# A change to a kernel

A Trainium2 kernel in raw Bass. Each change is traced through the code before it is run; then its result is given, and at the end why.

## The inputs

From the reference program:

~~~python
kernel_name = 'mk_adaln_attn_ffn_d1_seqx_r8_e46ab3'
~~~

The reference program's inputs, by name, type and shape:

~~~text
x: float32 [32, 32, 512]
itok_B_0_15: int32 [32]
L0_cond_weights: float32 [16, 32, 32]
L0_attn_wq: float32 [512, 4096]
L0_attn_wk: float32 [512, 1024]
L0_attn_wv: float32 [512, 1024]
L0_attn_wo: float32 [4096, 512]
L0_cond2_weights: float32 [16, 32, 32]
L0_ffn_qweight: float32 [512, 512]
L0_ffn_weight_scale: float32 []
L0_ffn_bias: float32 [512]
~~~

## The kernel

This version passes the check below. Parts that the changes do not touch are left out, as marked.

~~~python
from contextlib import ExitStack
import numpy as np
import concourse.bass as bass
from concourse import mybir
F32 = mybir.dt.float32
F32R = mybir.dt.float32r
BF16 = mybir.dt.bfloat16
I32 = mybir.dt.int32
ALU = mybir.AluOpType
ACT = mybir.ActivationFunctionType
AX_X = mybir.AxisListType.X
P = 128
BATCH, T, HID = 32, 32, 512
HEADS, KV, HD = 32, 8, 128
CONDS = 16
REP = HEADS // KV
ROWS = BATCH * T
TILES = ROWS // P
BPT = P // T
KC = HID // P
HALF = ROWS // 2
TPU = TILES // 2
BPU = HALF // T
ITEMS = 1 + REP
SCALE = 1.0 / float(np.sqrt(HD))
MASKED = -1.0e30
FP8_MAX = 448.0
EXP_BITS = 0x7F800000
HALF_BIT = 0x00400000
SHIFT = float(2 ** 20)
LEAST = 1.5 * 2.0 ** 14
C_COS, C_SIN, C_SVAL, C_CSEL, C_BLOCK, C_IDENT, C_TRI, C_ONE = 0, 32, 64, 68, 100, 104, 232, 360
C_WIDTH = C_ONE + P
V_LATE = 4
BY_POOL = (1, 3)
ITEM_BANK = [0, 1, 2, 0, 1]
def constant_table():
    theta, factor, hi_ff, lo_ff, orig_max = 500000.0, 8.0, 4.0, 1.0, 1024
    inv = 1.0 / theta ** (np.arange(0, HD, 2, dtype=np.float64) / HD)
    wavelen = 2.0 * np.pi / inv
    low_wl, high_wl = orig_max / lo_ff, orig_max / hi_ff
    smooth = (orig_max / wavelen - lo_ff) / (hi_ff - lo_ff)
    scaled = np.where(wavelen > low_wl, inv / factor, inv)
    mid = (wavelen <= low_wl) & (wavelen >= high_wl)
    scaled = np.where(mid, (1 - smooth) * inv / factor + smooth * inv, scaled).astype(np.float32)
    freqs = np.arange(T, dtype=np.float32)[:, None] * scaled[None, :]
    emb = np.concatenate([freqs, freqs], axis=-1)
    sign = np.where(np.arange(HD) < HD // 2, -1.0, 1.0).astype(np.float32)
    part = np.arange(P)
    table = np.zeros((P, C_WIDTH), np.float32)
    table[:, C_COS:C_COS + T] = np.cos(emb).T
    table[:, C_SIN:C_SIN + T] = np.sin(emb).T * sign[:, None]
    table[:, C_SVAL:C_SVAL + 4] = (P // T) * np.arange(4)[None, :] + part[:, None] // T
    table[:, C_CSEL:C_CSEL + T] = part[:, None] % T == np.arange(T)[None, :]
    table[:, C_BLOCK:C_BLOCK + 4] = part[:, None] // T == np.arange(4)[None, :]
    table[:, C_IDENT:C_IDENT + P] = np.eye(P)
    table[:T, C_TRI:C_TRI + P] = np.where(part[None, :] % T > np.arange(T)[:, None], MASKED, 0.0)
    table[0, C_ONE:C_ONE + P] = 1.0
    return table
def build(nc, x, itok, cond_w, wq, wk, wv, wo, cond2_w, qweight, w_scale, bias, consts, out):
    with ExitStack() as ctx:
        def sb(name, shape, dt=F32):
            return ctx.enter_context(nc.sbuf_tensor(name, shape, dt))
        def sem(name):
            return ctx.enter_context(nc.semaphore(name))
        cst = sb("cst", [P, C_WIDTH])
        ident_bf = sb("ident_bf", [P, P], BF16)
# ... lines 68 to 75 left out
        wk_hi = sb("wk_hi", [P, KC, HD], F32R)
        wk_lo = sb("wk_lo", [P, KC, HD], F32R)
# ... lines 78 to 80 left out
        raw_k = sb("raw_k", [P, KC, HD])
# ... lines 82 to 84 left out
        q_rot = sb("q_rot", [P, REP, HALF])
        k_rot = sb("k_rot", [P, HALF])
        q_cos = [sb(f"q_cos{i}", [P, HALF]) for i in range(2)]
# ... lines 88 to 96 left out
        v_hi = sb("v_hi", [P, TPU, HD], F32R)
        v_lo = sb("v_lo", [P, TPU, HD], F32R)
        wbd2 = sb("wbd2", [P, TILES, BPT, T])
        tok_i = sb("tok_i", [P, BATCH], I32)
        tok_f = sb("tok_f", [P, BATCH])
        tok_eq = sb("tok_eq", [P, 4, BATCH])
        wT = sb("wT", [P, KC, HID], BF16)
        wsc = sb("wsc", [P, 1])
        y_max = sb("y_max", [P, TILES])
        f_max = sb("f_max", [P, TILES])
        col = sb("col", [P, 12])
        row = sb("row", [1, 4])
        ones_r = sb("ones_r", [1, P], F32R)
        bank = [ctx.enter_context(nc.psum_tensor(f"bank{i}", [P, 512], F32)) for i in range(8)]
        q_ps = bank[0:3]
        s_ps = bank[3]
        o_ps = bank[4:6]
        w_ps = bank[6:8]
        sel_ps = [s_ps, o_ps[0]]
        dma_const, dma_x, dma_cond, dma_wv, dma_ffn = (sem(n) for n in ("dma_const", "dma_x0", "dma_cond", "dma_wv", "dma_ffn"))
        dma_x = [dma_x] + [sem(f"dma_x{i}") for i in range(1, TILES // 2)]
        dma_qk, dma_o, dma_out = sem("dma_qk"), sem("dma_o"), sem("dma_out")
        const_done = sem("const_done")
        tok_step, wc_step, sel_lhs, sel_lhs_pool = sem("tok_step"), sem("wc_step"), sem("sel_lhs"), sem("sel_lhs_pool")
        sel_mm, wbd_done = sem("sel_mm"), sem("wbd_done")
        h_mm, h_hi_done, h_lo_done = sem("h_mm"), sem("h_hi_done"), sem("h_lo_done")
        wv_hi_done, wv_lo_done, v_mm, v_copied = sem("wv_hi_done"), sem("wv_lo_done"), sem("v_mm"), sem("v_copied")
        w8_scaled, w8_step, wT_mm, wT_done = sem("w8_scaled"), sem("w8_step"), sem("wT_mm"), sem("wT_done")
        qk_hi_done, qk_lo_done, wo_hi_done, wo_lo_done = (sem(n) for n in ("qk_hi_done", "qk_lo_done", "wo_hi_done", "wo_lo_done"))
# ... lines 126 to 128 left out
        pv_mm, o_hi_done, o_lo_done, wo_mm, acc_done = (sem(n) for n in ("pv_mm", "o_hi_done", "o_lo_done", "wo_mm", "acc_done"))
        y_mm, y_copied, y_amax, tail_mm, tail_vec = (sem(n) for n in ("y_mm", "y_copied", "y_amax", "tail_mm", "tail_vec"))
        y_div_done, y_exp_done, y8_magic, y8_sum, y8_done = (
            sem(n) for n in ("y_div_done", "y_exp_done", "y8_magic", "y8_sum", "y8_done"))
        bias_step, bias_done, bias_hi_done = (sem(n) for n in ("bias_step", "bias_done", "bias_hi_done"))
        f_mm, f_amax, f_kept, f_step, f_div_done, f_clip, f_back, result, result_pool = (
            sem(n) for n in ("f_mm", "f_amax", "f_kept", "f_step", "f_div_done", "f_clip", "f_back", "result", "result_pool"))
# ... lines 136 to 151 left out
                    for a in (q_cos[0][:], q_cos[1][:], flat(s_nat), flat(s_exp))]
        wc_rest = k_rot[:, 256:512].rearrange("p (k n) -> p k n", k=4)
        wc_part = [flat(p_tr).bitcast(BF16)[:, i * 256:(i + 1) * 256].rearrange("p (k n) -> p k n", k=4)
                   for i in range(3)]
        wbd1 = [a[:].rearrange("p (t b d) -> p t b d", t=TPU, b=BPT) for a in q_swap]
        wcond = k_rot[:, 0:4 * 2 * T].rearrange("p (k n) -> p k n", k=4)
        w8 = lambda c: q_cos[c // 2][:].bitcast(BF16)[:, (c % 2) * HID:(c % 2 + 1) * HID]
        y8 = q_rot[:].bitcast(BF16).rearrange("p h (a n) -> p (h a) n", a=2)
        bias_row = raw_k[0:1].rearrange("p c n -> p (c n)")
        bias_sc = k_rot[0:1, :]
        bias_hi = wk_hi[0:1].rearrange("p c n -> p (c n)")
        bias_lo = wk_lo[0:1].rearrange("p c n -> p (c n)")
        y_div = lambda t: v_all[:, t, 0:HID]
        y_exp = lambda t: v_all[:, t, HID:2 * HID]
        f_div = lambda t: v_all[:, t, HID:2 * HID]
        f_keep = v_all[:, 0, 0:HID]
        by_t = lambda a: a.rearrange("p (b t) -> p b t", t=T)
        y_t = lambda t: (raw_q if t < TPU else raw_o)[:, t % TPU, :]
        y_sum = [flat(p_tr), flat(s_nat)]
        tmp_scaled = [s_nat[:].rearrange("p a t -> p (a t)"), s_exp[:].rearrange("p a t -> p (a t)")]
        tmp_sum = p_tr[:].rearrange("p a t -> p (a t)")
        def select_pair(eng, i):
            eq_b = tok_eq[:, :, 2 * i * BPT:2 * (i + 1) * BPT].unsqueeze(3).broadcast_to([P, 4, 2 * BPT, T])
            return eng.tensor_tensor(selector[i], eq_b, csel_b, ALU.mult)
        block = ctx.enter_context(nc.Block())
        @block.sync
        def _(sp):
            sp.dma_start(tok_i[:], itok.unsqueeze(0).broadcast_to([P, BATCH])).then_inc(dma_cond, 16)
            sp.dma_start(wcond[:, :, 0:T], cond_v).then_inc(dma_cond, 16)
            sp.dma_start(wcond[:, :, T:2 * T], cond2_v).then_inc(dma_cond, 16)
            sp.dma_start(cst[:], consts).then_inc(dma_const, 16)
            sp.dma_start(wsc[:], w_scale.broadcast_to([P, 1])).then_inc(dma_cond, 16)
            for t in range(0, TILES, 2):
                sp.dma_start(xacc[:, t:t + 2, :], x_rows[t:t + 2].rearrange("t p h -> p t h")).then_inc(dma_x[t // 2], 16)
                if t == 2:
                    sp.dma_start(raw_o[:], wv_v[:, :, 0:512]).then_inc(dma_wv, 16)
            sp.wait_ge(dma_wv, 16)
            sp.dma_start(raw_q[:], wv_v[:, :, 512:1024]).then_inc(dma_wv, 16)
            sp.dma_start(raw_k[:], wk_v[:, :, 0:HD]).then_inc(dma_qk, 16)
            sp.dma_start(q_rot[:], qw_v).then_inc(dma_ffn, 16)
            def load_weights(g):
                if isinstance(g, int) and g == 0:
                    sp.wait_ge(wv_lo_done, 2 * KC)
                else:
                    sp.wait_ge(qk_lo_done, g * ITEMS)
                    sp.dma_start(raw_k[:], wk_v[:, :, bass.ds(g * HD, HD)]).then_inc(dma_qk, 16)
                sp.dma_start(raw_q[:], wq_v[:, :, bass.ds(g * REP * HD, REP * HD)]).then_inc(dma_qk, 16)
                if not (isinstance(g, int) and g == 0):
                    sp.wait_ge(wo_lo_done, g * REP)
                sp.dma_start(raw_o[:], wo_v[:, bass.ds(g * REP, REP), :]).then_inc(dma_o, 16)
            load_weights(0)
            with sp.Fori(1, KV) as g:
                load_weights(g)
            sp.wait_ge(qk_lo_done, KV * ITEMS)
            sp.dma_start(bias_row, bias.unsqueeze(0)).then_inc(dma_ffn, 16)
            for t in range(TILES):
                if t in BY_POOL:
                    sp.wait_ge(result_pool, BY_POOL.index(t) + 1)
                else:
                    sp.wait_ge(result, t + 1 - sum(p < t for p in BY_POOL))
                sp.dma_start(out_rows[t], xacc[:, t, :]).then_inc(dma_out, 16)
            sp.wait_ge(dma_out, 16 * TILES)
        @block.gpsimd
        def _(pool):
            pool.memset(ones_r[:].bitcast(F32), 1.0)
            pool.memset(pb_hi[:].bitcast(F32), 0.0)
            pool.memset(pb_lo[:].bitcast(F32), 0.0).then_inc(const_done, 1)
            def qk_lo(g):
                for k in range(ITEMS):
                    pool.wait_ge(qk_hi_done, g * ITEMS + k + 1)
                    raw, hi, lo = ((raw_k[:], wk_hi[:], wk_lo[:]) if k == 0 else
                                   (w[:, :, (k - 1) * HD:k * HD] for w in (raw_q, wq_hi, wq_lo)))
                    pool.tensor_tensor(lo, raw, hi.bitcast(F32), ALU.subtract).then_inc(qk_lo_done, 1)
            def wo_lo_split(g, heads):
                for h in heads:
                    pool.wait_ge(wo_hi_done, g * REP + h + 1)
                    pool.tensor_tensor(wo_lo[:, h, :], raw_o[:, h, :], wo_hi[:, h, :].bitcast(F32),
                                       ALU.subtract).then_inc(wo_lo_done, 1)
            def v_low(g, r):
                u = 2 * g + r
                pool.wait_ge(v_hi_done, u + 1)
                pool.tensor_tensor(v_lo[:], v_all[:, r * TPU:(r + 1) * TPU, bass.ds(g * HD, HD)],
                                   v_hi[:].bitcast(F32), ALU.subtract).then_inc(v_lo_done, 1)
            def rope_add(g, r, k):
                n = 2 * ITEMS * g + ITEMS * r + k
                b = (ITEMS * r + k) % 2
                pool.wait_ge(rope_mul, n + 1)
                if not (isinstance(g, int) and 2 * g + r == 0):
                    pool.wait_ge(scores_mm, 2 * g + r)
                else:
                    pool.wait_ge(wT_done, 1)
                dst = k_rot[:] if k == 0 else q_rot[:, k - 1, :]
                pool.tensor_tensor(dst, q_cos[b][:], q_swap[b][:], ALU.add).then_inc(rope_done, 1)
            pool.wait_ge(tok_step, 2)
            for i in (0, 2):
                select_pair(pool, i).then_inc(sel_lhs_pool, 1)
            for c in range(2 * KC):
                raw, hi, lo = ((raw_o, wo_hi, wo_lo) if c < KC else (raw_q, o_hi, o_lo))
                pool.wait_ge(wv_hi_done, c + 1)
                pool.tensor_tensor(lo[:, c % KC, :], raw[:, c % KC, :], hi[:, c % KC, :].bitcast(F32),
                                   ALU.subtract).then_inc(wv_lo_done, 1)
            qk_lo(0)
            wo_lo_split(0, range(REP))
            def stage(cur, split_wo=None, split_qk=None):
                if split_wo is not None:
                    wo_lo_split(split_wo, range(0, 2))
                rope_add(*cur, 0)
                if split_wo is not None:
                    wo_lo_split(split_wo, range(2, 4))
                for k in range(1, ITEMS):
                    rope_add(*cur, k)
                if split_qk is not None:
                    qk_lo(split_qk)
                v_low(*cur)
# ... lines 266 to 276 left out
        def _(act):
# ... lines 278 to 348 left out
            def o_high(g, r, j):
                u = 2 * g + r
                act.wait_ge(pv_mm, TPU * u + j + 1)
                if not (isinstance(g, int) and u == 0):
                    act.wait_ge(wo_mm, TPU * u - TPU + j + 1)
                elif j == 0:
                    act.wait_ge(v_mm, 2 * TILES)
                act.activation(o_hi[:, j, :], o_ps[j % 2][:], ACT.Copy).then_inc(o_hi_done, 1)
            qk_high(0, range(ITEMS))
            wo_high(0, range(REP))
            def stage(cur, last, split_wo=None, split_qk=None):
                if split_wo is not None:
                    wo_high(split_wo, range(0, 2))
                swap(*cur, 0)
                if split_wo is not None:
                    wo_high(split_wo, range(2, 4))
                swap(*cur, 1)
                swap(*cur, 2)
                swap(*cur, 3)
                if last is not None:
                    o_high(*last, 0)
                    o_high(*last, 1)
                swap(*cur, 4)
                if split_qk is not None:
                    qk_high(split_qk, range(0, 2))
                if last is not None:
                    o_high(*last, 2)
                if split_qk is not None:
                    qk_high(split_qk, range(2, 4))
                if last is not None:
                    o_high(*last, 3)
                if split_qk is not None:
                    qk_high(split_qk, range(4, 5))
                if last is not None:
                    v_high(*cur)
                exponent(*cur)
                p_high(*cur)
                if last is None:
                    v_high(*cur)
# ... lines 388 to 393 left out
            stage((KV - 1, 1), (KV - 1, 0), split_wo=KV - 1)
            def y_copy(t):
                act.wait_ge(y_mm, t + 1)
                if t == 0:
                    act.wait_ge(qk_lo_done, KV * ITEMS)
                    act.wait_ge(wo_lo_done, KV * REP)
                act.activation(y_t(t), q_ps[t % 3][:], ACT.Copy).then_inc(y_copied, 1)
            last = (KV - 1, 1)
            for t in range(TPU - 1):
                y_copy(t)
            o_high(*last, 0)
            o_high(*last, 1)
            y_copy(TPU - 1)
            o_high(*last, 2)
            y_copy(TPU)
            o_high(*last, 3)
            for t in range(TPU + 1, TILES):
                y_copy(t)
            for t in range(TILES):
                if t == 0:
                    act.wait_ge(tail_vec, 4)
                act.activation(y_div(t), y_t(t), ACT.Copy, scale=col[:, 1:2]).then_inc(y_div_done, 1)
                if t == 1:
                    act.wait_ge(tail_vec, 5)
                if t > 0:
                    act.activation(y_exp(t), y_t(t), ACT.Copy, scale=col[:, 2:3]).then_inc(y_exp_done, 1)
                if t == 1:
                    act.wait_ge(bias_done, 1)
                    act.activation(bias_hi, bias_sc, ACT.Copy).then_inc(bias_hi_done, 1)
            act.wait_ge(f_amax, 1)
            act.activation(f_keep, bank[0][:], ACT.Copy).then_inc(f_kept, 1)
            act.wait_ge(tail_vec, 10)
            def f_divide(t):
                act.activation(f_div(t), f_keep if t == 0 else bank[t][:], ACT.Copy,
                               scale=col[:, 9:10]).then_inc(f_div_done, 1)
            for t in range(TILES):
                f_divide(t)
                if t - 1 in BY_POOL:
                    act.wait_ge(f_clip, t)
                    act.activation(f_div(t - 1), f_div(t - 1), ACT.Copy, scale=col[:, 7:8]).then_inc(f_back, 1)
        @block.tensor
        def _(pe):
            pe.wait_ge(wc_step, 5)
            for t in range(TILES):
                pe.wait_ge(sel_lhs if t // 2 % 2 else sel_lhs_pool, t // 4 + 1)
                for k in range(4):
                    for i in range(3):
# ... lines 441 to 443 left out
                if t % TPU == TPU - 1:
                    mm.then_inc(sel_mm, 1)
            for t in range(TILES):
                pe.wait_ge(wbd_done, 1 if t < TPU else 3)
                pe.wait_ge(dma_x[t // 2], 16)
                if t >= 3:
                    pe.wait_ge(h_lo_done, t - 2)
                for c in range(KC):
                    mm = pe.matmul(q_ps[t % 3][:, c * P:(c + 1) * P], xacc[:, t, c * P:(c + 1) * P],
                                   wbd1[t // TPU][:, t % TPU, :, :], start=True, stop=True)
                mm.then_inc(h_mm, 1)
            def three_pass(dst, pairs, first_wait=None):
                n = len(pairs)
                for i, ((l_hi, l_lo), (r_hi, r_lo)) in enumerate(pairs):
                    pe.matmul(dst, l_hi, r_hi, start=(i == 0), stop=False)
                    pe.matmul(dst, l_hi, r_lo, start=False, stop=False)
                    mm = pe.matmul(dst, l_lo, r_hi, start=False, stop=(i == n - 1))
                return mm
            def values(i):
                n, t = divmod(i, TILES)
                hi, lo = (wo_hi, wo_lo) if n == 0 else (o_hi, o_lo)
                if t == 0:
                    pe.wait_ge(wv_lo_done, KC * (n + 1))
                pe.wait_ge(h_lo_done, t + 1)
                if i >= 2:
                    pe.wait_ge(v_copied, i - 1)
                rows = slice(t * P, (t + 1) * P)
                three_pass(w_ps[i % 2][:], [((hT_hi[:, c, rows], hT_lo[:, c, rows]), (hi[:, c, :], lo[:, c, :]))
                                            for c in range(KC)]).then_inc(v_mm, 1)
            for i in range(2 * TILES - V_LATE):
                values(i)
                if i == TILES + 1:
                    pe.wait_ge(w8_step, 3 * KC)
                    pe.wait_ge(const_done, 4)
                    for c in range(KC):
                        dst = o_ps[c // 2][:].bitcast(BF16)
                        for d in range(KC):
                            mm = pe.transpose(dst[:, (c % 2) * 512 + d * P:(c % 2) * 512 + (d + 1) * P],
                                              w8(c)[:, d * P:(d + 1) * P], ident_bf[:])
                        if c % 2:
                            mm.then_inc(wT_mm, 1)
            def project(g, r, items):
                u = 2 * g + r
                zero = isinstance(g, int) and u == 0
                rows = slice(r * HALF, (r + 1) * HALF)
                for k in items:
                    n = 2 * ITEMS * g + ITEMS * r + k
                    if r == 0:
                        pe.wait_ge(qk_lo_done, g * ITEMS + k + 1)
                    if not zero:
                        pe.wait_ge(rope_mul, n - 2 if k in (0, 1) else (n - 4 if k == 2 else n - 2))
                    elif k >= 3:
                        pe.wait_ge(rope_mul, n - 2)
                    w = (wk_hi, wk_lo) if k == 0 else (wq_hi, wq_lo)
                    cols = slice(0, HD) if k == 0 else slice((k - 1) * HD, k * HD)
                    three_pass(q_ps[ITEM_BANK[k]][:],
                               [((w[0][:, c, cols], w[1][:, c, cols]), (hT_hi[:, c, rows], hT_lo[:, c, rows]))
                                for c in range(KC)]).then_inc(proj_mm, 1)
            def scores(g, r):
# ... lines 503 to 505 left out
                else:
                    pe.wait_ge(const_done, 4)
                pe.matmul(s_ps[:], tri_bf[:], pos_bf[:], start=True, stop=False, skip_group_check=True)
                pe.wait_ge(rope_done, ITEMS * (u + 1))
                for j in range(TPU):
                    for b in range(BPT):
                        cols = slice((j * BPT + b) * T, (j * BPT + b + 1) * T)
                        mm = pe.matmul(s_ps[T * b:T * (b + 1), j * P:(j + 1) * P], k_rot[:, cols], q_rot[:, :, cols],
                                       start=False, stop=True, skip_group_check=True)
                mm.then_inc(scores_mm, 1)
            def attend(g, r, j):
                u = 2 * g + r
                if j == 0:
                    pe.wait_ge(p_lo_done, BPT * (u + 1))
                    pe.wait_ge(v_lo_done, u + 1)
                if not (isinstance(g, int) and u == 0 and j < 2):
                    pe.wait_ge(o_lo_done, TPU * u + j - 1)
                elif j == 0:
                    pe.wait_ge(wT_done, 1)
                heads = slice(j * REP, (j + 1) * REP)
                three_pass(o_ps[j % 2][:], [((v_hi[:, j, :], v_lo[:, j, :]),
                                             (pb_hi[:, heads, :, :], pb_lo[:, heads, :, :]))]).then_inc(pv_mm, 1)
            def project_out(g, r, j):
                u = 2 * g + r
                if j == 0:
                    pe.wait_ge(wo_lo_done, REP * (g + 1))
                pe.wait_ge(o_lo_done, TPU * u + j + 1)
                if not (isinstance(g, int) and u == 0 and j < 2):
                    pe.wait_ge(acc_done, TPU * u + j - 1)
                elif j == 0:
                    pe.wait_ge(v_copied, 2 * TILES)
                three_pass(w_ps[j % 2][:],
                           [((o_hi[:, j, h * P:(h + 1) * P], o_lo[:, j, h * P:(h + 1) * P]),
                             (wo_hi[:, h, :], wo_lo[:, h, :])) for h in range(REP)]).then_inc(wo_mm, 1)
            def stage(cur, last, late_values=((), ())):
                project(*cur, range(ITEMS - 1 if last else ITEMS))
                for i in late_values[0]:
                    values(i)
                if last is not None:
                    attend(*last, 0)
                    attend(*last, 1)
                    project(*cur, range(ITEMS - 1, ITEMS))
                    for j in range(2):
                        project_out(*last, j)
                        attend(*last, j + 2)
                scores(*cur)
                if last is not None:
                    project_out(*last, 2)
                    project_out(*last, 3)
                for i in late_values[1]:
                    values(i)
# ... lines 557 to 562 left out
            def mix2(t):
                pe.wait_ge(acc_done, TPU * 2 * (KV - 1) + t + 1)
                if t == 0:
                    pe.wait_ge(rope_mul, 2 * ITEMS * KV)
                if t >= 3:
                    pe.wait_ge(y_copied, t - 2)
                for c in range(KC):
                    mm = pe.matmul(q_ps[t % 3][:, c * P:(c + 1) * P], xacc[:, t, c * P:(c + 1) * P],
                                   wbd2[:, t, :, :], start=True, stop=True)
                mm.then_inc(y_mm, 1)
            last = (KV - 1, 1)
            for t in range(TPU - 1):
# ... lines 575 to 582 left out
            attend(*last, 3)
            project_out(*last, 2)
            mix2(TPU + 1)
            project_out(*last, 3)
            mix2(TPU + 2)
            mix2(TPU + 3)
            def spread_max(n):
                ps = s_ps if n == 0 else q_ps[0]
                pe.wait_ge(tail_vec, 5 * n + 1)
                if n == 1:
                    pe.wait_ge(f_kept, 1)
                pe.transpose(ps[0:1, 0:P], col[:, 4 * n:4 * n + 1], ident).then_inc(tail_mm, 1)
                pe.wait_ge(tail_vec, 5 * n + 2)
                pe.matmul(ps[:, P:P + 1], cst[0:1, C_ONE:C_ONE + P], row[0:1, n:n + 1],
                          start=True, stop=True).then_inc(tail_mm, 1)
            spread_max(0)
            for t in range(TILES):
                if t == 0:
                    pe.wait_ge(y8_done, 1)
                    for c in range(KC):
                        pe.matmul(bank[t][:], y8[:, t, c * P:(c + 1) * P], wT[:, c, :], start=(c == 0), stop=False)
                    pe.wait_ge(bias_done, 2)
                    pe.matmul(bank[t][:], ones_r[:], bias_hi, start=False, stop=False)
                    pe.matmul(bank[t][:], ones_r[:], bias_lo, start=False, stop=True).then_inc(f_mm, 1)
                else:
                    pe.matmul(bank[t][:], ones_r[:], bias_hi, start=True, stop=False)
                    pe.matmul(bank[t][:], ones_r[:], bias_lo, start=False, stop=False)
                    pe.wait_ge(y8_done, t + 1)
                    for c in range(KC):
                        mm = pe.matmul(bank[t][:], y8[:, t, c * P:(c + 1) * P], wT[:, c, :], start=False,
                                       stop=(c == KC - 1))
                    mm.then_inc(f_mm, 1)
            spread_max(1)
        @block.vector
        def _(dve):
            dve.wait_ge(dma_cond, 64)
            dve.wait_ge(dma_const, 16)
            dve.tensor_copy(tok_f[:], tok_i[:]).then_inc(tok_step, 1)
            dve.tensor_copy(wc_part[0], wcond).then_inc(wc_step, 1)
            dve.wait_ge(tok_step, 1)
            dve.tensor_tensor(tok_eq[:], tok_f[:].unsqueeze(1).broadcast_to([P, 4, BATCH]),
                              cst[:, C_SVAL:C_SVAL + 4].unsqueeze(2).broadcast_to([P, 4, BATCH]),
                              ALU.is_equal).then_inc(tok_step, 1)
            dve.wait_ge(wc_step, 1)
            dve.tensor_tensor(wc_rest, wcond, wc_part[0], ALU.subtract).then_inc(wc_step, 1)
            dve.wait_ge(wc_step, 2)
            dve.tensor_copy(wc_part[1], wc_rest).then_inc(wc_step, 1)
            dve.wait_ge(wc_step, 3)
            dve.tensor_tensor(wc_rest, wc_rest, wc_part[1], ALU.subtract).then_inc(wc_step, 1)
            dve.wait_ge(wc_step, 4)
            dve.tensor_copy(wc_part[2], wc_rest).then_inc(wc_step, 1)
# ... lines 634 to 636 left out
            for half in range(2):
                dve.wait_ge(sel_mm, half + 1)
                picked = sel_ps[half][:, 0:TPU * 64].rearrange("p (t w d) -> p t w d", w=2, d=T)
                for w, dst in enumerate((wbd1[half], wbd2[:, half * TPU:(half + 1) * TPU])):
                    dve.tensor_tensor(dst, picked[:, :, w, :].unsqueeze(2).broadcast_to([P, TPU, BPT, T]), block_b,
                                      ALU.mult).then_inc(wbd_done, 1)
            def h_low(t):
                dve.wait_ge(h_hi_done, t + 1)
                cols = slice(t * P, (t + 1) * P)
                dve.tensor_tensor(hT_lo[:, :, cols], q_ps[t % 3][:].rearrange("p (c r) -> p c r", c=KC),
                                  hT_hi[:, :, cols].bitcast(F32), ALU.subtract).then_inc(h_lo_done, 1)
            for t in range(TILES):
                h_low(t)
            def round_e4m3(dst, scaled, plain, total, done, n):
                dve.tensor_scalar(scaled.bitcast(I32), scaled.bitcast(I32), EXP_BITS, HALF_BIT,
                                  ALU.bitwise_and, ALU.bitwise_or).then_inc(done, 1)
                dve.wait_ge(done, 3 * n + 1)
                dve.scalar_tensor_tensor(out=total, in0=scaled, scalar=LEAST, in1=plain, op0=ALU.max,
                                         op1=ALU.add).then_inc(done, 1)
                dve.wait_ge(done, 3 * n + 2)
                dve.scalar_tensor_tensor(out=dst, in0=scaled, scalar=LEAST, in1=total, op0=ALU.max,
                                         op1=ALU.subtract).then_inc(done, 1)
            def v_copy(i):
                n, t = divmod(i, TILES)
                dve.wait_ge(v_mm, i + 1)
                dve.tensor_copy(v_all[:, t, n * 512:(n + 1) * 512], w_ps[i % 2][:]).then_inc(v_copied, 1)
            for i in range(2 * TILES - V_LATE):
                v_copy(i)
                if TPU <= i < TPU + KC:
                    c = i - TPU
                    dve.wait_ge(w8_scaled, c + 1)
                    round_e4m3(w8(c), tmp_scaled[c % 2], q_rot[:, c, :], tmp_sum, w8_step, c)
                if i == TILES + 2:
                    for h in range(2):
                        dve.wait_ge(wT_mm, h + 1)
                        src = o_ps[h][:].bitcast(BF16).rearrange("p (a c o) -> p a c o", a=2, c=KC)
                        op = dve.tensor_copy(wT[:, :, h * 256:(h + 1) * 256].rearrange("p c (a o) -> p a c o", a=2), src)
                    op.then_inc(wT_done, 1)
            def rope(g, r, k):
                n = 2 * ITEMS * g + ITEMS * r + k
                b = (ITEMS * r + k) % 2
                dve.wait_ge(swap_done, n + 1)
                if not (isinstance(g, int) and 2 * g + r == 0 and k < 2):
                    dve.wait_ge(rope_done, n - 1)
                dve.tensor_tensor(by_t(q_swap[b][:]), by_t(q_swap[b][:]), sin_b, ALU.mult)
                dve.tensor_tensor(by_t(q_cos[b][:]), by_t(q_ps[ITEM_BANK[k]][:]), cos_b,
                                  ALU.mult).then_inc(rope_mul, 1)
            def soft(g, r, step):
                u = 2 * g + r
# ... lines 686 to 730 left out
            def stage(cur, last, late_values=((), ())):
                for k in range(4):
                    rope(*cur, k)
                if last is not None:
                    o_low(*last, 0)
                    o_low(*last, 1)
                rope(*cur, 4)
                for i in late_values[0]:
                    v_copy(i)
                if last is not None:
                    accumulate(*last, 0)
                    o_low(*last, 2)
                    accumulate(*last, 1)
                    o_low(*last, 3)
                for step in range(3):
                    soft(*cur, step)
                if last is not None:
                    accumulate(*last, 2)
                for step in range(3, 7):
                    soft(*cur, step)
                if last is not None:
                    accumulate(*last, 3)
                for i in late_values[1]:
                    v_copy(i)
                p_low(*cur)
            late = range(2 * TILES - V_LATE, 2 * TILES)
            stage((0, 0), None, (late[:V_LATE // 2], late[V_LATE // 2:]))
            stage((0, 1), (0, 0))
            with dve.Fori(1, KV) as g:
                stage((g, 0), (g - 1, 1))
                stage((g, 1), (g, 0))
            def y_largest(t):
                dve.wait_ge(y_copied, t + 1)
                dve.tensor_reduce(y_max[:, t:t + 1], y_t(t), AX_X, ALU.max,
                                  apply_absolute_value=True).then_inc(y_amax, 1)
            last = (KV - 1, 1)
            y_largest(0)
            y_largest(1)
            o_low(*last, 0)
            o_low(*last, 1)
# ... lines 771 to 782 left out
            def spread_largest(n, per_tile, ready):
                ps = s_ps if n == 0 else q_ps[0]
                dve.wait_ge(ready, TILES)
                dve.tensor_reduce(col[:, 4 * n:4 * n + 1], per_tile[:], AX_X, ALU.max).then_inc(tail_vec, 1)
                dve.wait_ge(tail_mm, 2 * n + 1)
                dve.tensor_reduce(row[0:1, n:n + 1], ps[0:1, 0:P], AX_X, ALU.max).then_inc(tail_vec, 1)
                dve.wait_ge(tail_mm, 2 * n + 2)
                return ps[:, P:P + 1]
            amax = spread_largest(0, y_max, y_amax)
            dve.tensor_scalar(col[:, 3:4], amax, 1e-12, 1.0 / FP8_MAX, ALU.max, ALU.mult).then_inc(tail_vec, 1)
            dve.wait_ge(tail_vec, 3)
            dve.reciprocal(col[:, 1:2], col[:, 3:4]).then_inc(tail_vec, 1)
            dve.wait_ge(tail_vec, 4)
            dve.tensor_scalar(col[:, 2:3], col[:, 1:2], SHIFT, None, ALU.mult).then_inc(tail_vec, 1)
            def magic(t):
                if t > 0:
                    dve.wait_ge(y_exp_done, t)
                else:
                    dve.wait_ge(bias_step, 1)
                dve.tensor_scalar(y_exp(t).bitcast(I32), y_exp(t).bitcast(I32), EXP_BITS, HALF_BIT,
                                  ALU.bitwise_and, ALU.bitwise_or).then_inc(y8_magic, 1)
            def f_largest(t):
                dve.wait_ge(f_mm, t + 1)
                dve.tensor_reduce(f_max[:, t:t + 1], bank[t][:], AX_X, ALU.max,
                                  apply_absolute_value=True).then_inc(f_amax, 1)
            dve.wait_ge(tail_vec, 5)
            dve.tensor_scalar(y_exp(0), y_t(0), col[:, 2:3], None, ALU.mult).then_inc(bias_step, 1)
            dve.tensor_scalar(col[:, 8:9], col[:, 3:4], wsc[:, 0:1], None, ALU.mult).then_inc(bias_step, 1)
            magic(0)
            dve.wait_ge(bias_step, 2)
            dve.reciprocal(col[0:1, 10:11], col[0:1, 8:9]).then_inc(bias_step, 1)
            for t in range(TILES):
                dve.wait_ge(y_div_done, t + 1)
                dve.wait_ge(y8_magic, t + 1)
                dve.scalar_tensor_tensor(out=y_sum[t % 2], in0=y_exp(t), scalar=LEAST, in1=y_div(t), op0=ALU.max,
                                         op1=ALU.add).then_inc(y8_sum, 1)
                if t == 0:
                    dve.wait_ge(bias_step, 3)
                    dve.wait_ge(dma_ffn, 32)
                    dve.tensor_scalar(bias_sc, bias_row, col[0:1, 10:11], None, ALU.mult).then_inc(bias_done, 1)
                elif t < TILES - 1:
                    magic(t + 1)
                dve.wait_ge(y8_sum, t + 1)
                dve.scalar_tensor_tensor(out=y8[:, t, :], in0=y_exp(t), scalar=LEAST, in1=y_sum[t % 2], op0=ALU.max,
                                         op1=ALU.subtract).then_inc(y8_done, 1)
                if t == 0:
                    magic(1)
                    dve.wait_ge(bias_hi_done, 1)
                    dve.tensor_tensor(bias_lo, bias_sc, bias_hi.bitcast(F32), ALU.subtract).then_inc(bias_done, 1)
                if t >= 2:
                    f_largest(t - 2)
            f_largest(TILES - 2)
            f_largest(TILES - 1)
            amax = spread_largest(1, f_max, f_amax)
            dve.tensor_scalar(col[:, 5:6], amax, col[:, 8:9], 1e-12, ALU.mult, ALU.max).then_inc(tail_vec, 1)
            dve.wait_ge(tail_vec, 8)
            dve.tensor_scalar(col[:, 7:8], col[:, 5:6], 1.0 / FP8_MAX, None, ALU.mult).then_inc(tail_vec, 1)
            dve.wait_ge(tail_vec, 9)
            dve.reciprocal(col[:, 6:7], col[:, 7:8]).then_inc(f_step, 1)
            dve.wait_ge(f_step, 1)
            dve.tensor_scalar(col[:, 9:10], col[:, 6:7], col[:, 8:9], None, ALU.mult).then_inc(tail_vec, 1)
            def clip(t):
                dve.wait_ge(f_div_done, t + 1)
                dve.tensor_scalar(f_div(t), f_div(t), FP8_MAX, -FP8_MAX, ALU.min, ALU.max).then_inc(f_clip, 1)
            clip(0)
            for t in range(TILES):
                if t in BY_POOL:
                    continue
                if t + 1 in BY_POOL:
                    clip(t + 1)
                dve.wait_ge(f_clip, t + 1)
                dve.scalar_tensor_tensor(out=xacc[:, t, :], in0=f_div(t), scalar=col[:, 7:8], in1=xacc[:, t, :],
                                         op0=ALU.mult, op1=ALU.add).then_inc(result, 1)
                following = t + 2 if t + 1 in BY_POOL else t + 1
                if following < TILES:
                    clip(following)
_INS = ["x", "itok_B_0_15", "L0_cond_weights", "L0_attn_wq", "L0_attn_wk", "L0_attn_wv", "L0_attn_wo",
        "L0_cond2_weights", "L0_ffn_qweight", "L0_ffn_weight_scale", "L0_ffn_bias"]
def kernel(**inputs):
    import concourse.bacc as bacc
    from concourse.bass_utils import run_bass_kernel_spmd
    nc = bacc.Bacc("TRN2", target_bir_lowering=False, num_devices=1)
    arrays, args = {}, []
    for name in _INS:
        a = np.ascontiguousarray(inputs[name])
        if a.ndim == 0:
            a = a.reshape(1)
        arrays[f"in_{name}"] = a
    arrays["in_constants"] = constant_table()
    for name, a in arrays.items():
        args.append(nc.dram_tensor(name, a.shape, mybir.dt.from_np(a.dtype), kind="ExternalInput").ap())
    out = nc.dram_tensor("out_0", (BATCH, T, HID), F32, kind="ExternalOutput").ap()
    build(nc, *args, out)
    r = run_bass_kernel_spmd(nc, [arrays], core_ids=[0])
    return r.results[0]["out_0"]
~~~

## The check

Each version is built for the chip and then run in the instruction-level simulator with its race detector on. The run must end, and the outputs must be finite and agree with the reference within bounds. A version can fail by a data race, a semaphore race, a deadlock, NaN or inf, wrong values, a read of memory that it has not written, or a refusal by the build. The simulator fills memory that was never written with NaN and refuses most reads of bytes that still belong to an earlier tile.

## Change 1, to the kernel above

~~~diff
--- before.py
+++ after.py
@@ -33,6 +33,7 @@
 C_WIDTH = C_ONE + P
 V_LATE = 4
 BY_POOL = (1, 3)
+BIAS_ROWS = 33
 ITEM_BANK = [0, 1, 2, 0, 1]
 def constant_table():
     theta, factor, hi_ff, lo_ff, orig_max = 500000.0, 8.0, 4.0, 1.0, 1024
@@ -100,13 +101,13 @@
         tok_i = sb("tok_i", [P, BATCH], I32)
         tok_f = sb("tok_f", [P, BATCH])
         tok_eq = sb("tok_eq", [P, 4, BATCH])
-        wT = sb("wT", [P, KC, HID], BF16)
+        w8 = sb("w8", [P, KC, HID], BF16)
         wsc = sb("wsc", [P, 1])
         y_max = sb("y_max", [P, TILES])
         f_max = sb("f_max", [P, TILES])
         col = sb("col", [P, 12])
         row = sb("row", [1, 4])
-        ones_r = sb("ones_r", [1, P], F32R)
+        ones_r = sb("ones_r", [BIAS_ROWS, P], F32R)
         bank = [ctx.enter_context(nc.psum_tensor(f"bank{i}", [P, 512], F32)) for i in range(8)]
         q_ps = bank[0:3]
         s_ps = bank[3]
@@ -116,7 +117,7 @@
         dma_const, dma_x, dma_cond, dma_wv, dma_ffn = (sem(n) for n in ("dma_const", "dma_x0", "dma_cond", "dma_wv", "dma_ffn"))
         dma_x = [dma_x] + [sem(f"dma_x{i}") for i in range(1, TILES // 2)]
         dma_qk, dma_o, dma_out = sem("dma_qk"), sem("dma_o"), sem("dma_out")
-        const_done = sem("const_done")
+        const_done, ones_zeroed = sem("const_done"), sem("ones_zeroed")
         tok_step, wc_step, sel_lhs, sel_lhs_pool = sem("tok_step"), sem("wc_step"), sem("sel_lhs"), sem("sel_lhs_pool")
         sel_mm, wbd_done = sem("sel_mm"), sem("wbd_done")
         h_mm, h_hi_done, h_lo_done = sem("h_mm"), sem("h_hi_done"), sem("h_lo_done")
@@ -155,12 +156,11 @@
                    for i in range(3)]
         wbd1 = [a[:].rearrange("p (t b d) -> p t b d", t=TPU, b=BPT) for a in q_swap]
         wcond = k_rot[:, 0:4 * 2 * T].rearrange("p (k n) -> p k n", k=4)
-        w8 = lambda c: q_cos[c // 2][:].bitcast(BF16)[:, (c % 2) * HID:(c % 2 + 1) * HID]
+        wT = [a[:].bitcast(BF16).rearrange("p (c o) -> p c o", c=KC // 2) for a in q_cos]
         y8 = q_rot[:].bitcast(BF16).rearrange("p h (a n) -> p (h a) n", a=2)
-        bias_row = raw_k[0:1].rearrange("p c n -> p (c n)")
-        bias_sc = k_rot[0:1, :]
-        bias_hi = wk_hi[0:1].rearrange("p c n -> p (c n)")
-        bias_lo = wk_lo[0:1].rearrange("p c n -> p (c n)")
+        bias_row = raw_k[0:BIAS_ROWS].rearrange("p c n -> p (c n)")
+        bias_sc = k_rot[0:BIAS_ROWS, :]
+        bias_parts = wk_hi[0:BIAS_ROWS].rearrange("p c n -> p (c n)")
         y_div = lambda t: v_all[:, t, 0:HID]
         y_exp = lambda t: v_all[:, t, HID:2 * HID]
         f_div = lambda t: v_all[:, t, HID:2 * HID]
@@ -203,7 +203,7 @@
             with sp.Fori(1, KV) as g:
                 load_weights(g)
             sp.wait_ge(qk_lo_done, KV * ITEMS)
-            sp.dma_start(bias_row, bias.unsqueeze(0)).then_inc(dma_ffn, 16)
+            sp.dma_start(bias_row, bias.unsqueeze(0).broadcast_to([BIAS_ROWS, HID])).then_inc(dma_ffn, 16)
             for t in range(TILES):
                 if t in BY_POOL:
                     sp.wait_ge(result_pool, BY_POOL.index(t) + 1)
@@ -213,7 +213,6 @@
             sp.wait_ge(dma_out, 16 * TILES)
         @block.gpsimd
         def _(pool):
-            pool.memset(ones_r[:].bitcast(F32), 1.0)
             pool.memset(pb_hi[:].bitcast(F32), 0.0)
             pool.memset(pb_lo[:].bitcast(F32), 0.0).then_inc(const_done, 1)
             def qk_lo(g):
@@ -239,7 +238,7 @@
                 if not (isinstance(g, int) and 2 * g + r == 0):
                     pool.wait_ge(scores_mm, 2 * g + r)
                 else:
-                    pool.wait_ge(wT_done, 1)
+                    pool.wait_ge(w8_step, 3 * KC)
                 dst = k_rot[:] if k == 0 else q_rot[:, k - 1, :]
                 pool.tensor_tensor(dst, q_cos[b][:], q_swap[b][:], ALU.add).then_inc(rope_done, 1)
             pool.wait_ge(tok_step, 2)
@@ -409,6 +408,12 @@
             o_high(*last, 3)
             for t in range(TPU + 1, TILES):
                 y_copy(t)
+            for h in range(2):
+                act.wait_ge(wT_mm, h + 1)
+                src = o_ps[h][:].bitcast(BF16).rearrange("p (a c o) -> p a c o", a=2, c=KC)
+                for i in range(2):
+                    dst = wT[i][:, :, 2 * h * P:2 * (h + 1) * P].rearrange("p c (a o) -> p a c o", a=2)
+                    act.activation(dst, src[:, :, 2 * i:2 * (i + 1), :], ACT.Copy).then_inc(wT_done, 1)
             for t in range(TILES):
                 if t == 0:
                     act.wait_ge(tail_vec, 4)
@@ -419,18 +424,19 @@
                     act.activation(y_exp(t), y_t(t), ACT.Copy, scale=col[:, 2:3]).then_inc(y_exp_done, 1)
                 if t == 1:
                     act.wait_ge(bias_done, 1)
-                    act.activation(bias_hi, bias_sc, ACT.Copy).then_inc(bias_hi_done, 1)
+                    act.activation(bias_parts, bias_sc, ACT.Copy).then_inc(bias_hi_done, 1)
             act.wait_ge(f_amax, 1)
             act.activation(f_keep, bank[0][:], ACT.Copy).then_inc(f_kept, 1)
-            act.wait_ge(tail_vec, 10)
+            act.wait_ge(tail_vec, 9)
             def f_divide(t):
                 act.activation(f_div(t), f_keep if t == 0 else bank[t][:], ACT.Copy,
                                scale=col[:, 9:10]).then_inc(f_div_done, 1)
             for t in range(TILES):
                 f_divide(t)
-                if t - 1 in BY_POOL:
-                    act.wait_ge(f_clip, t)
-                    act.activation(f_div(t - 1), f_div(t - 1), ACT.Copy, scale=col[:, 7:8]).then_inc(f_back, 1)
+                b = {BY_POOL[0] + 2: BY_POOL[0], BY_POOL[1] + 1: BY_POOL[1]}.get(t)
+                if b is not None:
+                    act.wait_ge(f_clip, b + 1)
+                    act.activation(f_div(b), f_div(b), ACT.Copy, scale=col[:, 7:8]).then_inc(f_back, 1)
         @block.tensor
         def _(pe):
             pe.wait_ge(wc_step, 5)
@@ -472,16 +478,6 @@
                                             for c in range(KC)]).then_inc(v_mm, 1)
             for i in range(2 * TILES - V_LATE):
                 values(i)
-                if i == TILES + 1:
-                    pe.wait_ge(w8_step, 3 * KC)
-                    pe.wait_ge(const_done, 4)
-                    for c in range(KC):
-                        dst = o_ps[c // 2][:].bitcast(BF16)
-                        for d in range(KC):
-                            mm = pe.transpose(dst[:, (c % 2) * 512 + d * P:(c % 2) * 512 + (d + 1) * P],
-                                              w8(c)[:, d * P:(d + 1) * P], ident_bf[:])
-                        if c % 2:
-                            mm.then_inc(wT_mm, 1)
             def project(g, r, items):
                 u = 2 * g + r
                 zero = isinstance(g, int) and u == 0
@@ -520,8 +516,6 @@
                     pe.wait_ge(v_lo_done, u + 1)
                 if not (isinstance(g, int) and u == 0 and j < 2):
                     pe.wait_ge(o_lo_done, TPU * u + j - 1)
-                elif j == 0:
-                    pe.wait_ge(wT_done, 1)
                 heads = slice(j * REP, (j + 1) * REP)
                 three_pass(o_ps[j % 2][:], [((v_hi[:, j, :], v_lo[:, j, :]),
                                              (pb_hi[:, heads, :, :], pb_lo[:, heads, :, :]))]).then_inc(pv_mm, 1)
@@ -586,6 +580,15 @@
             project_out(*last, 3)
             mix2(TPU + 2)
             mix2(TPU + 3)
+            pe.wait_ge(w8_step, 3 * KC)
+            pe.wait_ge(o_lo_done, 2 * TPU * KV)
+            for c in range(KC):
+                dst = o_ps[c // 2][:].bitcast(BF16)
+                for d in range(KC):
+                    mm = pe.transpose(dst[:, (c % 2) * 512 + d * P:(c % 2) * 512 + (d + 1) * P],
+                                      w8[:, c, d * P:(d + 1) * P], ident_bf[:])
+                if c % 2:
+                    mm.then_inc(wT_mm, 1)
             def spread_max(n):
                 ps = s_ps if n == 0 else q_ps[0]
                 pe.wait_ge(tail_vec, 5 * n + 1)
@@ -598,23 +601,26 @@
             spread_max(0)
             for t in range(TILES):
                 if t == 0:
+                    pe.wait_ge(wT_done, KC)
                     pe.wait_ge(y8_done, 1)
                     for c in range(KC):
-                        pe.matmul(bank[t][:], y8[:, t, c * P:(c + 1) * P], wT[:, c, :], start=(c == 0), stop=False)
+                        pe.matmul(bank[t][:], y8[:, t, c * P:(c + 1) * P], wT[c // 2][:, c % 2, :], start=(c == 0), stop=False)
                     pe.wait_ge(bias_done, 2)
-                    pe.matmul(bank[t][:], ones_r[:], bias_hi, start=False, stop=False)
-                    pe.matmul(bank[t][:], ones_r[:], bias_lo, start=False, stop=True).then_inc(f_mm, 1)
+                    pe.matmul(bank[t][:], ones_r[:], bias_parts, start=False, stop=True).then_inc(f_mm, 1)
                 else:
-                    pe.matmul(bank[t][:], ones_r[:], bias_hi, start=True, stop=False)
-                    pe.matmul(bank[t][:], ones_r[:], bias_lo, start=False, stop=False)
+                    pe.matmul(bank[t][:], ones_r[:], bias_parts, start=True, stop=False)
                     pe.wait_ge(y8_done, t + 1)
                     for c in range(KC):
-                        mm = pe.matmul(bank[t][:], y8[:, t, c * P:(c + 1) * P], wT[:, c, :], start=False,
+                        mm = pe.matmul(bank[t][:], y8[:, t, c * P:(c + 1) * P], wT[c // 2][:, c % 2, :], start=False,
                                        stop=(c == KC - 1))
                     mm.then_inc(f_mm, 1)
             spread_max(1)
         @block.vector
         def _(dve):
+            dve.memset(ones_r[:].bitcast(F32), 0.0).then_inc(ones_zeroed, 1)
+            dve.wait_ge(ones_zeroed, 1)
+            dve.memset(ones_r[0:1, :].bitcast(F32), 1.0)
+            dve.memset(ones_r[BIAS_ROWS - 1:BIAS_ROWS, :].bitcast(F32), 1.0)
             dve.wait_ge(dma_cond, 64)
             dve.wait_ge(dma_const, 16)
             dve.tensor_copy(tok_f[:], tok_i[:]).then_inc(tok_step, 1)
@@ -665,13 +671,7 @@
                 if TPU <= i < TPU + KC:
                     c = i - TPU
                     dve.wait_ge(w8_scaled, c + 1)
-                    round_e4m3(w8(c), tmp_scaled[c % 2], q_rot[:, c, :], tmp_sum, w8_step, c)
-                if i == TILES + 2:
-                    for h in range(2):
-                        dve.wait_ge(wT_mm, h + 1)
-                        src = o_ps[h][:].bitcast(BF16).rearrange("p (a c o) -> p a c o", a=2, c=KC)
-                        op = dve.tensor_copy(wT[:, :, h * 256:(h + 1) * 256].rearrange("p c (a o) -> p a c o", a=2), src)
-                    op.then_inc(wT_done, 1)
+                    round_e4m3(w8[:, c, :], tmp_scaled[c % 2], q_rot[:, c, :], tmp_sum, w8_step, c)
             def rope(g, r, k):
                 n = 2 * ITEMS * g + ITEMS * r + k
                 b = (ITEMS * r + k) % 2
@@ -760,8 +760,9 @@
                 stage((g, 0), (g - 1, 1))
                 stage((g, 1), (g, 0))
             def y_largest(t):
-                dve.wait_ge(y_copied, t + 1)
-                dve.tensor_reduce(y_max[:, t:t + 1], y_t(t), AX_X, ALU.max,
+                late = t >= TILES - 2
+                dve.wait_ge(y_mm if late else y_copied, t + 1)
+                dve.tensor_reduce(y_max[:, t:t + 1], q_ps[t % 3][:] if late else y_t(t), AX_X, ALU.max,
                                   apply_absolute_value=True).then_inc(y_amax, 1)
             last = (KV - 1, 1)
             y_largest(0)
@@ -810,7 +811,7 @@
             dve.tensor_scalar(col[:, 8:9], col[:, 3:4], wsc[:, 0:1], None, ALU.mult).then_inc(bias_step, 1)
             magic(0)
             dve.wait_ge(bias_step, 2)
-            dve.reciprocal(col[0:1, 10:11], col[0:1, 8:9]).then_inc(bias_step, 1)
+            dve.reciprocal(col[0:BIAS_ROWS, 10:11], col[0:BIAS_ROWS, 8:9]).then_inc(bias_step, 1)
             for t in range(TILES):
                 dve.wait_ge(y_div_done, t + 1)
                 dve.wait_ge(y8_magic, t + 1)
@@ -819,43 +820,50 @@
                 if t == 0:
                     dve.wait_ge(bias_step, 3)
                     dve.wait_ge(dma_ffn, 32)
-                    dve.tensor_scalar(bias_sc, bias_row, col[0:1, 10:11], None, ALU.mult).then_inc(bias_done, 1)
+                    dve.tensor_scalar(bias_sc, bias_row, col[0:BIAS_ROWS, 10:11], None, ALU.mult).then_inc(bias_done, 1)
                 elif t < TILES - 1:
                     magic(t + 1)
                 dve.wait_ge(y8_sum, t + 1)
                 dve.scalar_tensor_tensor(out=y8[:, t, :], in0=y_exp(t), scalar=LEAST, in1=y_sum[t % 2], op0=ALU.max,
                                          op1=ALU.subtract).then_inc(y8_done, 1)
                 if t == 0:
+                    dve.tensor_scalar(col[:, 5:6], col[:, 8:9], 1.0 / FP8_MAX, None, ALU.mult).then_inc(bias_step, 1)
                     magic(1)
                     dve.wait_ge(bias_hi_done, 1)
-                    dve.tensor_tensor(bias_lo, bias_sc, bias_hi.bitcast(F32), ALU.subtract).then_inc(bias_done, 1)
+                    low = slice(BIAS_ROWS - 1, BIAS_ROWS)
+                    dve.tensor_tensor(bias_parts[low], bias_sc[low], bias_parts[low].bitcast(F32),
+                                      ALU.subtract).then_inc(bias_done, 1)
                 if t >= 2:
                     f_largest(t - 2)
             f_largest(TILES - 2)
             f_largest(TILES - 1)
             amax = spread_largest(1, f_max, f_amax)
-            dve.tensor_scalar(col[:, 5:6], amax, col[:, 8:9], 1e-12, ALU.mult, ALU.max).then_inc(tail_vec, 1)
+            dve.tensor_scalar(col[:, 7:8], amax, col[:, 5:6], 1e-12 / FP8_MAX, ALU.mult, ALU.max).then_inc(tail_vec, 1)
             dve.wait_ge(tail_vec, 8)
-            dve.tensor_scalar(col[:, 7:8], col[:, 5:6], 1.0 / FP8_MAX, None, ALU.mult).then_inc(tail_vec, 1)
-            dve.wait_ge(tail_vec, 9)
             dve.reciprocal(col[:, 6:7], col[:, 7:8]).then_inc(f_step, 1)
             dve.wait_ge(f_step, 1)
             dve.tensor_scalar(col[:, 9:10], col[:, 6:7], col[:, 8:9], None, ALU.mult).then_inc(tail_vec, 1)
             def clip(t):
                 dve.wait_ge(f_div_done, t + 1)
                 dve.tensor_scalar(f_div(t), f_div(t), FP8_MAX, -FP8_MAX, ALU.min, ALU.max).then_inc(f_clip, 1)
-            clip(0)
-            for t in range(TILES):
-                if t in BY_POOL:
-                    continue
-                if t + 1 in BY_POOL:
-                    clip(t + 1)
+            def add_back(t):
                 dve.wait_ge(f_clip, t + 1)
                 dve.scalar_tensor_tensor(out=xacc[:, t, :], in0=f_div(t), scalar=col[:, 7:8], in1=xacc[:, t, :],
                                          op0=ALU.mult, op1=ALU.add).then_inc(result, 1)
-                following = t + 2 if t + 1 in BY_POOL else t + 1
-                if following < TILES:
-                    clip(following)
+            clip(0)
+            clip(1)
+            add_back(0)
+            clip(2)
+            clip(3)
+            add_back(2)
+            clip(4)
+            add_back(4)
+            clip(5)
+            clip(6)
+            add_back(5)
+            clip(7)
+            add_back(6)
+            add_back(7)
 _INS = ["x", "itok_B_0_15", "L0_cond_weights", "L0_attn_wq", "L0_attn_wk", "L0_attn_wv", "L0_attn_wo",
         "L0_cond2_weights", "L0_ffn_qweight", "L0_ffn_weight_scale", "L0_ffn_bias"]
 def kernel(**inputs):
~~~

### Trace

1. Hunks in order.
- `BIAS_ROWS = 33`; SBUF `wT` becomes `w8` (same size); `ones_r` grows to [33, P]; new semaphore `ones_zeroed`.
- Views: `wT` now aliases `q_cos[0..1]`; `bias_row`, `bias_sc` take 33 partitions; `bias_parts` (on `wk_hi`) replaces `bias_hi`/`bias_lo`.
- SP: bias DMA broadcast to 33 rows.
- Pool: `ones_r` memset removed; first `rope_add` waits `w8_step` 12 instead of `wT_done`.
- ACT: four copies from `o_ps[0..1]` (banks 4, 5) into `wT`; `bias_parts` copy; `tail_vec` 10 becomes 9; `f_back` reordered.
- PE: transposes move to the tail; `wT_done` wait leaves `attend`; FFN matmuls use `wT[c // 2]`, one bias matmul.
- DVE: `ones_r` memsets; `round_e4m3` writes `w8`; the `wT` copy is removed; `y_largest` reads `q_ps` for t = 6, 7; bias on 33 rows; `col[:, 5:6]` precomputed; clip/add order written out.

2. The late `y_largest`. TILES = 8, so `late` holds for t = 6 and 7. DVE runs `dve.wait_ge(y_mm if late else y_copied, t + 1)` and reduces `q_ps[t % 3][:]`: for t = 6, `y_mm` ≥ 7 and bank 0; for t = 7, `y_mm` ≥ 8 and bank 1. ACT's `y_copy(t)` runs `act.wait_ge(y_mm, t + 1)` and then `act.activation(y_t(t), q_ps[t % 3][:], ACT.Copy)`: the same count, the same bank, all 128 partitions. The producer is ordered: `mm.then_inc(y_mm, 1)` sits on the last matmul of `mix2`.

3. Are the two readers of bank 0 at t = 6 ordered against each other? ACT reaches `y_copy(6)` after `y_copy(5)`, and its only wait is `y_mm` ≥ 7; nothing there names `y_amax`. DVE's `y_largest(5)` waits `y_copied` ≥ 6, which covers `y_copy(5)` and not `y_copy(6)`. `y_largest(6)` then waits only `y_mm` ≥ 7. The DVE lines that call `y_largest(2..7)` (771 to 782) are left out; the calls must exist since `dve.wait_ge(ready, TILES)` needs eight `y_amax` increments. Neither printed function holds a wait that ties the two reads. The old `y_copied` wait was that tie. The Trainium skill, "PSUM — Partial Sum Buffer", states that any two different engines on one bank and quadrant at once raise a collision error, a ScalarE read with a VectorE read included, and that colliding readers mostly get wrong data. So t = 6 on bank 0 and t = 7 on bank 1 are unordered two-engine accesses to one bank, released by one increment.

4. Later writers of those banks. The FFN writes bank 0 after `spread_max(0)`, which waits `tail_vec` ≥ 1, raised after `y_amax` ≥ 8; DVE's reads are finished. ACT's reads are covered by `y8_done` ≥ 1, through `y_div_done`, which follows the copies on ACT's FIFO queue. Closed.

5. Waits removed with the early transpose block: `w8_step` 12, `const_done` 4, `wT_done` in `attend` and `rope_add`. `const_done` 4 (for `ident_bf`) is still waited in `scores`, long before the tail. `rope_add(0,0,k)` overwrites `q_rot`, which `round_e4m3` reads as `plain`; `pool.wait_ge(w8_step, 3 * KC)` is met after the last of 12 increments, so those reads are done. `rope` writes `q_cos`, which no longer holds `w8`, so that hazard is gone. The first `attend` writes `o_ps[0]`, also `sel_ps[1]`; DVE read it before `h_low`, and PE waited `h_lo_done` 8 in `values(7)`. Nothing is left open here.

6. Tail transposes into banks 4 and 5. They wait `o_lo_done` ≥ 2·4·8 = 64, all 16 units × 4. `o_low` is left out; `attend` uses the same semaphore to guard reuse of `o_ps` (`o_lo_done, TPU * u + j - 1`). Outputs start at even bf16 offsets with runs of 128, which meets the aligned-pair rule for 2-byte transposes. `wT_mm` rises after c = 1 and c = 3: 1 then 2. ACT reads bank 4 at `wT_mm` ≥ 1 while PE writes bank 5, a different bank. `w8` is written by `round_e4m3` for c = 0..3 before `w8_step` 12.

7. Layout of `wT`. `q_cos[i]` as bf16 is 1024 wide, viewed [P, 2, 512]. Source `a` is the old chunk c = 2h + a, source `c` is d. `src[:, :, 2i:2i+2, :]` goes to `wT[i][:, c', (2h + a)·128 + o]` with d = 2i + c'. The matmul reads `wT[c // 2][:, c % 2, :]`, which is d = c. Same values as before. `wT_done` rises 4 times, and PE waits `KC` = 4.

8. Does the `wT` copy overwrite `q_cos` under a reader? The last `rope_add` raises `rope_done` to 80; `scores(7,1)` waits 5·16 = 80 on PE, the transposes follow, and ACT waits `wT_mm`. Ordered. FFN writes to banks 4 and 5 come after `wT_done` 4. No cycle arises: ACT's `y_copy(7)` needs `y_mm` 8, issued before the transposes, and `tail_vec` 4 is waited only after the copies.

9. Bias. All 33 rows of `bias_row` are written by the DMA (`dma_ffn` 32), `bias_sc` by DVE, `bias_parts` by ACT. Row 32 becomes `bias_sc − hi`; both SBUF inputs start at partition 32, the same quadrant. `ones_r` is 0 except rows 0 and 32, so the matmul gives hi + lo; rows 1..31 are finite and weighted 0. The write over zero is ordered by `ones_zeroed`. The two memsets of 1.0 carry no increment, but later DVE increments that PE waits on follow them in the FIFO queue. `col[0:33, 8:9]` is written on all partitions before `bias_step` 2. PE waits `bias_done` 2. A 33-row contraction starts at partition 0.

10. Tail counts. `tail_vec`: 1, 2 (spread), 3, 4, 5, then 6, 7 (second spread), 8 (`col[:, 7:8]`), 9 (`col[:, 9:10]`). ACT waits 9, matching. `col[:, 5:6]` is written at t = 0 with a `bias_step` increment that no one waits on; many DVE instructions and self-waits on later `y8_sum` counts lie before its use. max(amax·s/448, 1e-12/448) equals the old value up to rounding.

11. Clip order. The map is {3: 1, 4: 3}: `f_back` for tile 1 after `f_divide(3)` needs `f_clip` 2, from `clip(1)`, needing `f_div_done` 2; tile 3 after `f_divide(4)` needs `f_clip` 4. Both are reachable. Clips run 0..7 in order; `add_back` runs 0, 2, 4, 5, 6, 7, giving `result` 1..6, as SP expects (t = 4 waits 3, t = 7 waits 6).

12. Weighing. Steps 4 to 11 close on printed waits, with the 33-row fp32r matmul and the unsignalled memsets as small remaining risks. Step 3 does not close: ACT and DVE read bank 0, then bank 1, behind the same `y_mm` count, on every schedule without an order. The doubt is whether the detector counts read against read; the cited page treats it as a collision. The forecast is a PSUM bank conflict reported as a data race at `y_largest(6)` against `y_copy(6)`.

Verdict before the run: it fails with a data race (chance of passing: 22 in 100).

### Result

The version failed with a data race.

~~~text
PsumBankConflict: PSUM bank conflict (core 0): Activation READ(bank0) and the earlier DVE READ(bank0) both use PSUM bank 0, partitions 0-31, and nothing orders them: the earlier instruction is DVE instruction #523 and engine Activation is only synchronized with DVE instructions through #520.
Prior Instruction I-2603 : DVE TensorReduce wait:S[y_mm]>=7 out=[dt.float32@y_max_set+6:[[8, 128], [1, 1]]] in=[dt.float32@bank0_set:[[512, 128], [1, 512]]] op=AluOpType.max axis=AxisListType.X apply_absolute_value=True  update:S[y_amax]++1
Current Instruction I-853 : ACT Activation wait:S[y_mm]>=7 out=[dt.float32@raw_o_set+1024:[[2048, 128], [1, 512]]] in=[dt.float32@bank0_set:[[512, 128], [1, 512]], 0, 1, 0] func=ActivationFunctionType.Copy  update:S[y_copied]++1
~~~

## Trying a fix

Step 3 found this. DVE's `TensorReduce` #523 and ACT's copy both read bank 0 behind `y_mm` ≥ 7, while Activation is synchronized with DVE only through #520. Bank 1 at t = 7 has the same gap. ACT must wait for each late `y_amax`.

~~~diff
--- before.py
+++ after.py
@@ -397,4 +397,6 @@
                     act.wait_ge(qk_lo_done, KV * ITEMS)
                     act.wait_ge(wo_lo_done, KV * REP)
+                if t >= TILES - 2:
+                    act.wait_ge(y_amax, t + 1)
                 act.activation(y_t(t), q_ps[t % 3][:], ACT.Copy).then_inc(y_copied, 1)
             last = (KV - 1, 1)
~~~

ACT copies banks 0 and 1 only after `y_amax` reaches 7 and 8, so the reads are ordered. No printed wait for `y_copied` exceeds 6, so no cycle shows, provided the left-out calls run in ascending order. The copies of tiles 6 and 7 complete before `y_div` reads them, through `y_div_done` and `bias_done`. The remaining risk is a later fault in the new bias or tail code that the first one hid. Chance of passing: 84 in 100.

The patched version passed the check.

The run confirms that the added waits clear the reported conflict; the patched version was not run on a chip. This is a cure. It fixes one of two legal orders: DVE reads first, so ACT's copy now waits for DVE even where it could have finished before DVE reached the bank. "ACT must wait" is too strong: DVE could wait for `y_copied` and still read PSUM. "ACT copies banks 0 and 1 only after" holds for tiles 6 and 7. The forecast assumes left-out call order.

## Why change 1 failed

The deciding rule comes from the Trainium skill, "PSUM — Partial Sum Buffer": two engines must not use one bank and quadrant at once, read against read included. A chip would be harmed whenever the reads overlap (not run on a chip here). Before the change DVE waited for ACT's copy and then read the SBUF copy `y_t(t)`, so it never read the bank here.

The trace in hindsight. Step 3 decided it and holds. The run settles the doubt of step 12: the detector counts read against read on one PSUM bank. Step 3 rested on left-out lines for the later `y_largest` calls; the message confirms the call for t = 6. Step 6 rested on the left-out `o_low` to guard banks 4 and 5. The second conflict, t = 7 on bank 1, was not run alone; the patched version orders it with the same wait. The 33-row matmul and unsignalled memsets of step 12 remain in the patched version and the check accepts them, which settles nothing about the chip.

To carry over. When a change moves a read from an SBUF copy back to the PSUM bank it was copied from, list every engine that reads that bank in the same quadrant and check that waits order readers on different engines against each other, directly or through a chain. A shared wait on the producing matmul does not do so.
